# A change to a kernel

A Trainium2 kernel in raw Bass. Each change is traced through the code before it is run; then its result is given, and at the end why.

## The inputs

From the reference program:

~~~python
kernel_name = 'mk_seq_preln_d2_jaxref_r8_31c526'
~~~

The reference program's inputs, by name, type and shape:

~~~text
L0_attn_x: float32 [2, 1024, 128]
L0_attn_Wq: float32 [128, 128]
L0_attn_bq: float32 [128]
L0_attn_Wk: float32 [128, 128]
L0_attn_bk: float32 [128]
L0_attn_Wv: float32 [128, 128]
L0_attn_bv: float32 [128]
L0_attn_Wo: float32 [128, 128]
L0_attn_bo: float32 [128]
L0_ffn_w_gate: float32 [352, 128]
L0_ffn_w_up: float32 [352, 128]
L0_ffn_w_down: float32 [128, 352]
L1_attn_log_A: float32 [128, 32]
L1_attn_B_w: float32 [32, 128]
L1_attn_B_b: float32 [32]
L1_attn_C_w: float32 [32, 128]
L1_attn_C_b: float32 [32]
L1_attn_D_skip: float32 [128]
L1_attn_dt_w: float32 [128, 128]
L1_attn_dt_b: float32 [128]
L1_ffn_gate_w: float32 [128, 8]
L1_ffn_w1: float32 [8, 128, 512]
L1_ffn_b1: float32 [8, 512]
L1_ffn_w2: float32 [8, 512, 128]
L1_ffn_b2: float32 [8, 128]
~~~

## The kernel

This version passes the check below. Parts that the changes do not touch are left out, as marked.

~~~python
from contextlib import ExitStack
import numpy as np
import concourse.bass as bass
from concourse import mybir
F32 = mybir.dt.float32
BF16 = mybir.dt.bfloat16
F32R = mybir.dt.float32r
I32 = mybir.dt.int32
ALU = mybir.AluOpType
ACT = mybir.ActivationFunctionType
AX = mybir.AxisListType
P = 128
# ... lines 13 to 17 left out
BANK = 512
# ... lines 19 to 21 left out
HD = D // HEADS
QUAD = 4
PASSES = BATCH * HEADS // QUAD
QC = QUAD * HD
KT = SEQ // P
PARTS = 3
PROD = PARTS * PARTS * HD
ROWS = 96
ATT_SCALE = 1.0 / float(np.sqrt(np.float32(HD)))
VW = 16
STEPS = 2 * KT
MAX_TILES = 2
PASS_TILES = QUAD * KT
LEAD = 22
SETS = 3
BELOW = float(np.nextafter(np.float32(1.0), np.float32(0.0)))
EXP_BITS = 0x7F800000
HALF_BIT = 0x00400000
PAIRS = TILES // 2
FFN = 352
PEEL = 12
RING = 4
QB = 16
NSTATE = 32
ROUNDS = NSTATE // RING
TURNED_FROM = 3
EXPERTS = 8
HIDDEN = 512
HT = HIDDEN // P
UNITS = 2 * CHUNKS
WF = 6 * D + FFN
QMAX = 4 * FFN
def build_kernel(nc, i, out):
    ctx = ExitStack()
    def sb(name, shape, dt=F32):
        return ctx.enter_context(nc.sbuf_tensor(name, shape, dt))
    def sem(name):
        return ctx.enter_context(nc.semaphore(name))
    with ctx:
        ps = ctx.enter_context(nc.psum_tensor("ps", [P, 8, BANK], F32))
        x = sb("x", [P, TILES, D])
        xc = sb("xc", [P, TILES, D])
        sq = sb("sq", [P, TILES, D])
        xt = sb("xt", [P, TOKENS])
        ident = sb("ident", [P, P])
        stat = sb("stat", [P, 4, TILES])
        zero = sb("zero", [P, 2])
        none_b = sb("none_b", [P, 2], BF16)
        expo = sb("expo", [P, TILES])
        wf = sb("wf", [P, WF])
        wfq = sb("wfq", [P, WF])
        wgu_t = sb("wgu_t", [P, 2, FFN])
        wd_t = sb("wd_t", [P, 3, D])
        wdt = sb("wdt", [P, D])
        wbc = sb("wbc", [P, 2, D])
        cols = sb("cols", [P, 4])
        log_a = sb("log_a", [P, NSTATE])
        sel = sb("sel", [P, NSTATE])
        sel_b = sb("sel_b", [P, NSTATE], BF16)
        wgate = sb("wgate", [P, EXPERTS])
        b1r = sb("b1r", [EXPERTS * HT, P])
        b2 = sb("b2", [EXPERTS, D])
        tri = sb("tri", [P, EXPERTS, EXPERTS])
        ssm_t = sb("ssm_t", [P, 3, D])
        b1t = sb("b1t", [P, (EXPERTS + 2) * HT])
        b1_now = sb("b1_now", [P, 2, HT])
        phase = ExitStack()
        def sb(name, shape, dt=F32):
            return phase.enter_context(nc.sbuf_tensor(name, shape, dt))
        w4 = sb("w4", [P, 4, D])
        perm = sb("perm", [P, 2, P])
        cos = sb("cos", [P, SEQ])
        sin = sb("sin", [P, SEQ])
        rot = sb("rot", [P, 2, 3, BANK])
        rest = sb("rest", [P, 2, BANK])
        parts = sb("parts", [P, CHUNKS, PARTS, BANK], BF16)
        fill = sb("fill", [4 * (ROWS - PROD), 2, 2 * BANK], BF16)
        stacks = [[sb(f"{w}{n}", [ROWS, 2, QUAD, BANK], BF16) for w in ("qs", "ks")] for n in reversed(range(SETS))][::-1]
        qs, ks = ([pair[n] for pair in stacks] for n in range(2))
        qm, km = ([sb(f"{w}{n}", [P, 2, BANK], BF16) for n in range(SETS)] for w in ("qm", "km"))
        prob = sb("prob", [P, 8, BANK])
        vq = [sb(f"vq{n}", [P, KT, QUAD, VW]) for n in range(SETS)]
        v = sb("v", [P, PASSES, KT, QC])
        wt = sb("wt", [P, 6, D])
        bqk = sb("bqk", [P, 2])
        bperm = sb("bperm", [P, 2, 2])
        bv_all = sb("bv_all", [P, D])
        bo_all = sb("bo_all", [P, D])
        nmax = sb("nmax", [P, 2, 16])
        nmax_k = sb("nmax_k", [P, 2, 2, QUAD, 4])
        nmax_p = sb("nmax_p", [P, 32], BF16)
        nmax_t = sb("nmax_t", [P, 2, 32], BF16)
        o_sb = sb("o_sb", [P, 2, BANK])
        den = sb("den", [P, BATCH, HEADS * SEQ // P])
        rden = sq[:].rearrange("p (b t) c -> p b (t c)", b=BATCH)
        num = sb("num", [P, TOKENS])
        phase.close()
        fx = sb("fx", [P, 2, QMAX])
        fe = sb("fe", [P, 2, QMAX])
        fblk = sb("fblk", [P, 2, 3, QMAX // QB])
        hid = sb("hid", [P, 2, QMAX])
        hid_q = sb("hid_q", [P, 2, QMAX])
        hid_t = sb("hid_t", [P, 3, BANK])
        gu = sb("gu", [P, 2, 2, QMAX])
        phase.close()
        cbr = sb("cbr", [P, RING, SEQ])
        abar = sb("abar", [P, RING, SEQ])
        hst = sb("hst", [P, RING, SEQ])
        hc = sb("hc", [P, RING, SEQ])
        dtx = sb("dtx", [P, TOKENS])
        ln_u = sb("ln_u", [P, SEQ])
        a_neg = sb("a_neg", [P, NSTATE])
        dt = sb("dt", [P, TOKENS])
        zt = sb("zt", [P, TOKENS])
        bc32 = sb("bc32", [P, 2, TOKENS])
        bcp = sb("bcp", [P, TOKENS], BF16)
        dtb = sb("dtb", [P, 2, KT, D])
        dtxt = sb("dtxt", [P, BATCH, KT, D])
        bt = sb("bt", [P, BATCH, KT, NSTATE])
        phase.close()
        w12 = [t[:, 0:2 * HIDDEN].rearrange("p (m c) -> p m c", c=HIDDEN) for t in (wf, wfq)]
        w12_h = sb("w12_h", [P, 2, 2, HIDDEN], F32R)
        w12_l = sb("w12_l", [P, 2, 2, HIDDEN], F32R)
        xh = sb("xh", [P, TOKENS], F32R)
        xl = sb("xl", [P, TOKENS], F32R)
        act_t = sb("act_t", [P, 2, HT, BANK])
        act_h = sb("act_h", [P, 2, HT, BANK], F32R)
        act_l = sb("act_l", [P, 2, HT, BANK], F32R)
        gate = sb("gate", [P, 2, TOKENS])
        term = sb("term", [P, BANK])
        acc = sb("acc", [P, TOKENS])
        lg = sb("lg", [P, TILES, EXPERTS])
        gt = sb("gt", [P, TILES, EXPERTS, EXPERTS])
        eq = sb("eq", [P, TILES, EXPERTS, EXPERTS])
        rank = sb("rank", [P, TILES, EXPERTS])
        is01 = sb("is01", [P, 2, TILES, EXPERTS])
        top = sb("top", [P, 6, TILES])
        comb = sb("comb", [P, TILES, EXPERTS])
        comb_t = sb("comb_t", [EXPERTS, TOKENS])
        phase.close()
        q_dram = nc.dram_tensor("q_dram", (PASSES, 2, PARTS, QC, BANK), BF16, kind="Internal").ap()
        k_dram = nc.dram_tensor("k_dram", (PASSES, 2, PARTS, QC, BANK), BF16, kind="Internal").ap()
        o_dram = nc.dram_tensor("o_dram", (PASSES, P, SEQ), F32, kind="Internal").ap()
        c_dram = nc.dram_tensor("c_dram", (EXPERTS, TOKENS), F32, kind="Internal").ap()
        s_dram = nc.dram_tensor("s_dram", (BATCH, NSTATE, SEQ), F32, kind="Internal").ap()
# ... lines 167 to 176 left out
        s_v1 = sem("s_v1")
# ... lines 178 to 192 left out
        s_qk = [sem(f"s_qk{n}") for n in range(SETS)]
# ... lines 194 to 198 left out
        s_st = sem("s_st")
        s_exp = sem("s_exp")
        s_pv = sem("s_pv")
# ... lines 202 to 226 left out
        s_w34 = sem("s_w34")
        s_dtw_ps = sem("s_dtw_ps")
        s_dtw = sem("s_dtw")
        s_zps = sem("s_zps")
        s_z = sem("s_z")
        s_e = sem("s_e")
        s_u = sem("s_u")
        s_ln = sem("s_ln")
        s_dt = sem("s_dt")
        s_bp = sem("s_bp")
        s_bp2 = sem("s_bp2")
        s_bp3 = sem("s_bp3")
        s_rest3 = sem("s_rest3")
        s_bc = sem("s_bc")
        s_a = sem("s_a")
        s_abar = sem("s_abar")
        s_bb = sem("s_bb")
        s_dxt_ps = sem("s_dxt_ps")
        s_dxt = sem("s_dxt")
        s_dtb = sem("s_dtb")
        s_tdb = sem("s_tdb")
        s_c_out = [sem(f"s_c_out{n}") for n in range(BATCH)]
        s_c = [sem(f"s_c{n}") for n in range(RING)]
        s_dbx = sem("s_dbx")
        s_scan = sem("s_scan")
        s_hc = sem("s_hc")
        s_y3 = sem("s_y3")
        s_selb = sem("s_selb")
        s_lgps = sem("s_lgps")
        s_diff = sem("s_diff")
        s_ediff = sem("s_ediff")
        s_comb = sem("s_comb")
        s_combt_ps = sem("s_combt_ps")
        s_combt = sem("s_combt")
        s_b2 = sem("s_b2")
        s_l1 = sem("s_l1")
        s_gelu = sem("s_gelu")
        s_l2 = sem("s_l2")
        s_moe = sem("s_moe")
        s_acc = sem("s_acc")
        s_mstep = sem("s_mstep")
        s_xh = sem("s_xh")
        s_xl = sem("s_xl")
        s_w_h = sem("s_w_h")
        s_w_l = sem("s_w_l")
        s_act_h = sem("s_act_h")
        s_act_l = sem("s_act_l")
        s_term = sem("s_term")
        s_comb_out = sem("s_comb_out")
        s_gate = [sem(f"s_gate{n}") for n in range(2)]
        s_back = sem("s_back")
        s_final = sem("s_final")
        block = ctx.enter_context(nc.Block())
        count = {"dve": 0, "pool": 0}
        def dve_step(ins):
            count["dve"] += 1
            ins.then_inc(s_v1, 1)
            nc.vector.wait_ge(s_v1, count["dve"])
        def pool_step(ins):
            count["pool"] += 1
            ins.then_inc(s_p1, 1)
# ... lines 288 to 293 stand in the diff
            return m >= TURNED_FROM and (m % 4 != 2 if m < 12 else m % 3 != 0)
        def turned_before(m):
            return sum(turned(j) for j in range(m))
        BT_BANK = (6, 4)
        Z_BANK, B_BANK, C_BANK = (3, 3, 4, 6), (2, 2, 7, 4), (1, 1, 5, 7)
        def norm_dve_a(k, h):
            a, b = h * TILES // 2, (h + 1) * TILES // 2
            dve_step(nc.vector.tensor_reduce(stat[:, 0, a:b], x[:, a:b, :], AX.X, ALU.add))
            dve_step(nc.vector.tensor_scalar(stat[:, 1, a:b], stat[:, 0, a:b], 1.0 / D, None, ALU.mult))
            if k % 2:
                nc.vector.wait_ge(s_turned, 4 * k)
            nc.vector.tensor_tensor(xc[:, a:b, :], x[:, a:b, :], bc(stat[:, 1, a:b], D),
                                    ALU.subtract).then_inc(s_centred, 1)
        def norm_dve_var(k, h):
            a, b = h * TILES // 2, (h + 1) * TILES // 2
            nc.vector.wait_ge(s_squared, 2 * k + h + 1)
            nc.vector.tensor_reduce(stat[:, 2, a:b], sq[:, a:b, :], AX.X, ALU.add).then_inc(s_var, 1)
        def norm_dve_scale(k, h):
            a, b = h * TILES // 2, (h + 1) * TILES // 2
            u = 2 * k + h
            nc.vector.wait_ge(s_rstd, u + 1)
            nc.vector.wait_ge(s_centred, u + 1)
            nc.vector.tensor_tensor(xc[:, a:b, :], xc[:, a:b, :], bc(stat[:, 3, a:b], D),
                                    ALU.mult).then_inc(s_normed, 1)
        def norm_dve_b(k, h):
            norm_dve_var(k, h)
            norm_dve_scale(k, h)
        def norm_act(k, h):
            a, b = h * TILES // 2, (h + 1) * TILES // 2
            u = 2 * k + h
            nc.scalar.wait_ge(s_centred, u + 1)
            if k:
                nc.scalar.wait_ge(s_var, u - 1)
            if k == 2:
                nc.scalar.wait_ge(s_turned, 4 * k + 2 * (h - 1))
            nc.scalar.activation(sq[:, a:b, :], xc[:, a:b, :], ACT.Square).then_inc(s_squared, 1)
        def norm_pool(k, h):
            a, b = h * TILES // 2, (h + 1) * TILES // 2
            u = 2 * k + h
            nc.gpsimd.wait_ge(s_var, u + 1)
            if k:
                nc.gpsimd.wait_ge(s_normed, u - 1)
            pool_step(nc.gpsimd.tensor_scalar(stat[:, 3, a:b], stat[:, 2, a:b], 1.0 / D, EPS, ALU.mult, ALU.add))
            nc.gpsimd.tensor_tensor(stat[:, 3, a:b], stat[:, 3, a:b], expo[:, a:b], ALU.pow).then_inc(s_rstd, 1)
        def turn_pe(k, g, bank=None):
            bank = g if bank is None else bank
            nc.tensor.wait_ge(s_normed, 2 * k + g // 2 + 1)
            if k:
                nc.tensor.wait_ge(s_xt, 4 * (k - 1) + g + 1)
            for j in range(4):
                mm = nc.tensor.transpose(ps[:, bank, j * P:(j + 1) * P], xc[:, 4 * g + j, :], ident[:])
            mm.then_inc(s_turned, 1)
        def turn_act(k, g, bank=None):
            bank = g if bank is None else bank
            nc.scalar.wait_ge(s_turned, 4 * k + g + 1)
            if k == 2:
                nc.scalar.wait_ge(s_gu, PAIRS * (1 + g // 2))
            if k == 3:
                nc.scalar.wait_ge(s_skip, BATCH)
            nc.scalar.activation(xt[:, g * BANK:(g + 1) * BANK], ps[:, bank, :], ACT.Copy).then_inc(s_xt, 1)
        X_PIECE = (1, 4)
        HID_PIECE = (2, 3, 5, 6)
        def blocks(ap):
            return ap.rearrange("p (b k) -> p b k", k=QB)
        def x_half(t, h):
            return t[:, 8 * h:8 * h + 8, :].rearrange("p t c -> p (t c)")
        def quant(n, src, dst, ready, free=None, scaled=None, before_last=None, reduced=None):
            w = src.shape[1]
            blk = fblk[:, n % 2, :, 0:w // QB]
            q, e = fx[:, n % 2, 0:w], fe[:, n % 2, 0:w]
            nc.vector.wait_ge(*ready)
            if n >= 2:
                nc.vector.wait_ge(s_quant, n - 1)
            dve_step(nc.vector.tensor_reduce(blk[:, 0], blocks(src), AX.X, ALU.max, apply_absolute_value=True))
            dve_step(nc.vector.tensor_scalar(blk[:, 1], blk[:, 0], 1.0 / 6.0, 1e-12, ALU.mult, ALU.max))
            dve_step(nc.vector.reciprocal(blk[:, 2], blk[:, 1]))
            if reduced:
                reduced()
            dve_step(nc.vector.scalar_tensor_tensor(blocks(q), blocks(src), BELOW, bc(blk[:, 2], QB), ALU.mult, ALU.mult))
            if scaled:
                scaled()
            dve_step(nc.vector.tensor_scalar(e.bitcast(I32), q.bitcast(I32), EXP_BITS, HALF_BIT,
                                             ALU.bitwise_and, ALU.bitwise_or))
            dve_step(nc.vector.tensor_scalar(e, e, 1.5, 2.0 ** 22, ALU.max, ALU.mult))
            dve_step(nc.vector.tensor_tensor(q, q, e, ALU.add))
            dve_step(nc.vector.tensor_tensor(q, q, e, ALU.subtract))
            if before_last:
                before_last()
            if free:
                nc.vector.wait_ge(*free)
            nc.vector.tensor_tensor(blocks(dst), blocks(q), bc(blk[:, 1], QB), ALU.mult).then_inc(s_quant, 1)
        N_CONST = 6 + 4 + 2
        N_W34 = 3 + 16 + 6
        LOADS = 16 * (2 * (PARTS + 1) + 1)
        HEAD_LOADS = 16 * 2 * 3 * QUAD
        @block.sync
        def _(sp):
            xv = i["L0_attn_x"].rearrange("b (t p) c -> p (b t) c", p=P)
            for h in range(2):
                sp.dma_start(x[:, 8 * h:8 * h + 8, :], xv[:, 8 * h:8 * h + 8, :]).then_inc(s_x[h], 16)
            sp.dma_start(ident[:], i["ident"]).then_inc(s_const, 16)
            for n, w in enumerate(("Wq", "Wk", "Wv", "Wo")):
                sp.dma_start(w4[:, n, :], i["L0_attn_" + w]).then_inc(s_const, 16)
            sp.dma_start(perm[:], i["perm"].rearrange("n p c -> p n c")).then_inc(s_const, 16)
            for n, b in enumerate(("bq", "bk")):
                sp.dma_start(bqk[:, n:n + 1], i["L0_attn_" + b].rearrange("(p o) -> p o", o=1)).then_inc(s_const, 16)
            sp.dma_start(cos[:], i["cos"]).then_inc(s_const, 16)
            sp.dma_start(sin[:], i["sin"]).then_inc(s_const, 16)
            for b, t in (("bv", bv_all), ("bo", bo_all)):
                sp.dma_start(t[:], i["L0_attn_" + b].rearrange("(o c) -> o c", o=1).to_broadcast([P, D])).then_inc(s_const, 16)
            sp.wait_ge(s_fill, 1)
            for n in range(SETS):
                for k, t in enumerate((qs[n], ks[n])):
                    sp.dma_start(t[PROD:ROWS].rearrange("n f (a h) t -> n (f a) (h t)", h=2), fill[:, k]).then_inc(s_set, 16)
            sp.wait_ge(s_wfz, 1)
            for n, w in enumerate(("gate", "up")):
                src = i["L0_ffn_w_" + w]
                sp.dma_start(wf[:, 3 * n * D:(3 * n + 2) * D].rearrange("p (t c) -> p t c", c=D),
                             src[0:2 * P].rearrange("(t p) c -> p t c", p=P)).then_inc(s_wf, 16)
                sp.dma_start(wf[0:FFN - 2 * P, (3 * n + 2) * D:(3 * n + 3) * D], src[2 * P:FFN]).then_inc(s_wf, 16)
            sp.dma_start(wf[:, 6 * D:WF], i["L0_ffn_w_down"]).then_inc(s_wf, 16)
            col = lambda name: i["L1_attn_" + name].rearrange("(p o) -> p o", o=1)
            sp.dma_start(wdt[:], i["L1_attn_dt_w"]).then_inc(s_w34, 16)
            sp.dma_start(cols[:, 0:1], col("dt_b")).then_inc(s_w34, 16)
            sp.dma_start(cols[:, 3:4], col("D_skip")).then_inc(s_w34, 16)
            for n in range(4):
                rows = slice(NSTATE * n, NSTATE * (n + 1))
                for m, w in enumerate("BC"):
                    sp.dma_start(wbc[rows, m], i[f"L1_attn_{w}_w"]).then_inc(s_w34, 16)
                    sp.dma_start(cols[rows, 1 + m:2 + m], col(w + "_b")).then_inc(s_w34, 16)
            sp.dma_start(log_a[:], i["L1_attn_log_A"]).then_inc(s_w34, 16)
            sp.dma_start(sel[:], i["sel"]).then_inc(s_w34, 16)
            sp.dma_start(wgate[:], i["L1_ffn_gate_w"]).then_inc(s_w34, 16)
            sp.dma_start(b1r[:], i["L1_ffn_b1"].rearrange("e (h p) -> (e h) p", p=P)).then_inc(s_w34, 16)
            sp.dma_start(b2[:], i["L1_ffn_b2"]).then_inc(s_w34, 16)
            sp.dma_start(tri[:], i["tri"]).then_inc(s_w34, 16)
            def store_parts(u):
                c, kind = divmod(u, 2)
                sp.wait_ge(s_part3, u + 1)
                dst = (q_dram, k_dram)[kind]
                for g in range(QUAD):
                    sp.dma_start(dst[4 * (c // 2) + g, c % 2].rearrange("n c t -> c n t"),
                                 parts[QC * g:QC * g + QC, u % CHUNKS]).then_inc(s_parts_out[u % CHUNKS], 16)
            def load_heads(it, p, f):
                for h in range(QUAD):
                    q, k = (t[bass.ds(it, 1), f].rearrange("o n (d h) t -> (o n d) h t", h=QUAD)[0:2 * HD, h]
                            for t in (q_dram, k_dram))
                    sp.dma_start(km[p][32 * h:32 * h + 32, f], k.unsqueeze(0).to_broadcast([2, 2 * HD, BANK])).then_inc(s_qm[p], 16)
                    for a in range(2):
                        sp.dma_start(qm[p][32 * h + 16 * a:32 * h + 16 * a + 16, f],
                                     q[HD * a:HD * a + HD].unsqueeze(0).to_broadcast([2, HD, BANK])).then_inc(s_qm[p], 16)
            def load(it, p):
                for f in range(2):
                    sp.dma_start(qs[p][0:PROD, f], q_dram[bass.ds(it, 1), f].rearrange(
                        "o n (d h) t -> (o n d) (h t)", h=QUAD).unsqueeze(1).to_broadcast([PARTS * HD, PARTS, QUAD * BANK])).then_inc(s_qk[p], 16)
                    for a in range(PARTS):
                        sp.dma_start(ks[p][HD * PARTS * a:HD * PARTS * (a + 1), f], k_dram[bass.ds(it, 1), f].rearrange(
                            "o n (d h) t -> d (o n) (h t)", h=QUAD)).then_inc(s_qk[p], 16)
                sp.dma_start(qs[p][PROD:PROD + 2], fill[0:16, 0, 0:BANK]).then_inc(s_qk[p], 16)
            def store_maxima(it, p, half):
                sp.wait_ge(s_nmax, 2 * it + half + 1)
                for z in range(4):
                    sp.dma_start(
                        qs[p][PROD:PROD + 2, half].rearrange("n h (q t) -> n (h q) t", t=P)[:, :, 32 * z:32 * z + 32],
                        nmax_t[32 * z:32 * z + 32, half, :]).then_inc(s_nrow[half], 16)
            def store_out(it, half):
                sp.wait_ge(s_o, 2 * it + half + 2)
                sp.dma_start(o_dram[bass.ds(it, 1), :, half * BANK:(half + 1) * BANK].rearrange("o r t -> (o r) t"),
                             o_sb[:, half, :]).then_inc(s_o_out[half], 16)
            for u in range(CHUNKS):
                store_parts(u)
            for n in range(CHUNKS):
                sp.wait_ge(s_parts_out[n], 16 * QUAD)
            sp.wait_ge(s_set, 16 * 2 * SETS)
            load(0, 0)
            load(1, 1)
            load_heads(1, 1, 0)
            store_maxima(0, 0, 0)
            load_heads(1, 1, 1)
            load(2, 2)
            def one_pass(it, p, more, again=None, meanwhile=None):
                store_maxima(it, p, 1)
                if it + 2 < PASSES:
                    for f in range(2):
                        load_heads(it + 2, (p + 2) % SETS, f)
                if it == 0:
                    for u in range(CHUNKS, 2 * CHUNKS):
                        store_parts(u)
                    for n in range(CHUNKS):
                        sp.wait_ge(s_parts_out[n], 16 * QUAD * 2)
                store_out(it, 0)
                if more:
                    store_maxima(it + 1, (p + 1) % SETS, 0)
                if meanwhile:
                    meanwhile()
                store_out(it, 1)
                if again is not None:
                    sp.wait_ge(s_pv, STEPS * (it + 1))
                    load(again, p)
            def load_out(b):
                sp.wait_ge(s_o_out[0], 16 * (4 * b + 4 + 1))
                sp.wait_ge(s_o_out[1], 16 * (4 * b + 4 + 1))
                rows = o_dram[4 * b:4 * b + 4].rearrange("q (h r) t -> (q h) r t", r=32)
                sp.dma_start(den[:, b], rows[:, HD]).then_inc(s_od[b], 16)
                sp.dma_start(num[:, b * SEQ:(b + 1) * SEQ], rows[:, 0:HD]).then_inc(s_num, 16)
            def load_denominators(b):
                sp.wait_ge(s_rden, b + 1)
                sp.dma_start(r_dram[b].rearrange("h (c t) -> (h c) t", c=P // HEADS), den[:, b]).then_inc(s_od[b], 16)
                sp.wait_ge(s_od[b], 32)
                sp.dma_start(rden[:, b], r_dram[b].unsqueeze(1).to_broadcast([HEADS, HD, SEQ])).then_inc(s_num, 16)
                sp.wait_ge(s_num, 32 * (b + 1))
                sp.sem_inc(s_ready, 1)
            for it in range(PASSES):
                one_pass(it, it % SETS, it < PASSES - 1, it + SETS if it + SETS < PASSES else None,
                         {4: lambda: load_out(0), 5: lambda: load_denominators(0)}.get(it))
            load_out(1)
            load_denominators(1)
            def load_expert(e, p):
                sp.dma_start(w12[p][:, 0], i["L1_ffn_w1"][bass.ds(e, 1)].rearrange("o c h -> c (o h)")).then_inc(s_w12[p], 16)
                sp.dma_start(w12[p][:, 1].rearrange("p (t c) -> p t c", c=D),
                             i["L1_ffn_w2"][bass.ds(e, 1)].rearrange("o (t p) c -> p (o t) c", p=P)).then_inc(s_w12[p], 16)
            def load_gate(e, p):
                sp.dma_start(gate[:, p], c_dram[bass.ds(e, 1)].to_broadcast([P, TOKENS])).then_inc(s_gate[p], 16)
# ... lines 517 to 553 left out
        def _(pool):
            nc.gpsimd.memset(zero[:], 0.0)
            nc.gpsimd.memset(none_b[:], 0.0)
            nc.gpsimd.memset(fill[:, 0], 0.0)
            nc.gpsimd.memset(fill[:, 1], 1.0).then_inc(s_fill, 1)
# ... lines 559 to 562 left out
            for n in range(SETS):
                ins = nc.gpsimd.memset(vq[n][:], 1.0)
# ... lines 565 to 570 left out
            for u in range(2 * CHUNKS):
# ... lines 572 to 575 left out
                nc.gpsimd.tensor_tensor(rest[:, b], rot[:, b, 2], parts[:, u % CHUNKS, 0], ALU.subtract).then_inc(s_rest, 1)
# ... lines 577 to 579 left out
            def values(it, p):
                nc.gpsimd.tensor_copy(vq[p][:, :, :, 0:HD], v[:, bass.ds(it, 1)].rearrange(
# ... lines 582 to 585 left out
            with pool.Fori(1, PASSES // SETS) as r:
                for p in range(SETS):
                    pool.wait_ge(s_pv, STEPS * (SETS * (r - 1) + p + 1))
                    values(SETS * r + p, p)
            for p in range(PASSES % SETS):
                pool.wait_ge(s_pv, STEPS * (SETS * (PASSES // SETS - 1) + p + 1))
# ... lines 592 to 597 left out
                m = NSTATE * b + n
                pool.wait_ge(s_scan, m + 1)
                pool.wait_ge(s_c[slot], 16 * (NSTATE // RING * b + turn + 1))
                if not (isinstance(m, int) and m < RING):
                    pool.wait_ge(s_y3, m - RING + 1)
                nc.gpsimd.tensor_tensor(hc[:, slot], hst[:, slot], cbr[:, slot], ALU.mult).then_inc(s_hc, 1)
            def outflows(b, k):
                for n in range(RING):
                    outflow(b, RING * k + n, n, k)
            pool.wait_ge(s_normed, 6)
            for b in range(BATCH):
                pool.wait_ge(s_dt, 2 * (b + 1))
                if b == 0:
                    outflows(0, 0)
                with pool.Fori(0 if b else 1, ROUNDS) as k:
                    outflows(b, k)
            def split_weights(e, p):
                pool.wait_ge(s_w12[p], 16 * (e + 2 - p))
                nc.gpsimd.tensor_tensor(w12_h[:, p], w12[p], zero[:].unsqueeze(2).to_broadcast([P, 2, HIDDEN]),
                                        ALU.subtract).then_inc(s_w_h, 1)
                pool.wait_ge(s_w_h, e + 1)
                nc.gpsimd.tensor_tensor(w12_l[:, p], w12[p], w12_h[:, p].bitcast(F32), ALU.subtract).then_inc(s_w_l, 1)
            pool.wait_ge(s_hc, BATCH * NSTATE)
            norm_pool(3, 0)
            pool.wait_ge(s_rstd, 7)
            split_weights(0, 0)
            pool.wait_ge(s_w_l, 1)
            norm_pool(3, 1)
            pool.wait_ge(s_rstd, 8)
            split_weights(1, 1)
            with pool.Fori(1, EXPERTS // 2) as k:
                for p in range(2):
                    split_weights(2 * k + p, p)
        @block.scalar
        def _(act):
            for h in range(2):
                norm_act(0, h)
            act.wait_ge(s_wt_ps, 1)
            nc.scalar.activation(wt[:, 0:4, :], ps[:, 4, :], ACT.Copy).then_inc(s_wt, 1)
            nc.scalar.activation(wt[:, 4:6, :], ps[:, 5, 0:2 * D], ACT.Copy).then_inc(s_wt, 1)
            nc.scalar.activation(bperm[:], ps[:, 5, 2 * D:2 * D + 4].rearrange("p (n k) -> p n k", k=2), ACT.Copy).then_inc(s_wt, 1)
            def second_part(u):
                act.wait_ge(s_rest, u + 1)
                nc.scalar.activation(parts[:, u % CHUNKS, 1], rest[:, u % 2], ACT.Copy).then_inc(s_part2, 1)
            turn_act(0, 0)
            turn_act(0, 1)
            for u in range(2 * CHUNKS):
                b = u % 2
                act.wait_ge(s_rope, u + 1)
                if u >= CHUNKS:
                    act.wait_ge(s_parts_out[u % CHUNKS], 16 * QUAD)
                nc.scalar.activation(parts[:, u % CHUNKS, 0], rot[:, b, 2], ACT.Copy).then_inc(s_part1, 1)
                if u:
                    second_part(u - 1)
                if u == 2:
                    turn_act(0, 2)
                    turn_act(0, 3)
            second_part(2 * CHUNKS - 1)
            def one_pass(it, first, between={}):
                for s in range(STEPS):
                    if s in between:
# ... lines 659 to 668 stand in the diff
                evacuate(it, 1)
            def evacuate(it, half):
                act.wait_ge(s_pv, STEPS * it + KT * (half + 1))
                act.wait_ge(s_o_out[half], 16 * (it + 1))
                nc.scalar.activation(o_sb[:, half], ps[:, 7], ACT.Copy).then_inc(s_o, 1)
            for half in range(2):
                act.sem_inc(s_o_out[half], 16)
            with act.Fori(0, PASSES // SETS) as r:
                for p in range(SETS):
                    one_pass(SETS * r + p, 4 * STEPS * p)
            one_pass(PASSES - 2, 0)
            def turned_weights():
                act.wait_ge(s_wft_ps, 1)
                nc.scalar.activation(wgu_t[:], ps[:, 1:3, 0:FFN], ACT.Copy).then_inc(s_wft, 1)
                nc.scalar.activation(wd_t[:, 0:2], ps[:, 3, 0:2 * D].rearrange("p (t c) -> p t c", c=D), ACT.Copy).then_inc(s_wft, 1)
                nc.scalar.activation(wd_t[0:FFN - 2 * P, 2], ps[0:FFN - 2 * P, 3, 2 * D:3 * D], ACT.Copy).then_inc(s_wft, 1)
            def turned_x(g, bank):
                act.wait_ge(s_turned, 4 + g + 1)
                act.wait_ge(s_v_ps, 4)
                nc.scalar.activation(xt[:, g * BANK:(g + 1) * BANK], ps[:, bank, :], ACT.Copy).then_inc(s_xt, 1)
            def turned_hidden(g):
                for j in range(3):
                    rows = min(P, FFN - j * P)
                    act.wait_ge(s_ht_ps, 3 * g + j + 1)
                    if g:
                        act.wait_ge(s_down, g)
                    nc.scalar.activation(hid_t[0:rows, j], ps[0:rows, 4 + j], ACT.Copy).then_inc(s_ht, 1)
            def evacuated(p):
                g, m = divmod(p, 2)
                w = slice(m * 2 * FFN, (m + 1) * 2 * FFN)
                if g >= 2:
                    act.wait_ge(s_hid, 2 * g - 2)
                act.wait_ge(s_gu, 2 * p + 1)
                nc.scalar.activation(gu[:, g % 2, 0, w].rearrange("p (t c) -> p t c", c=FFN), ps[:, 0:2, 0:FFN],
                                     ACT.Silu).then_inc(s_silu, 1)
                act.wait_ge(s_gu, 2 * p + 2)
                nc.scalar.activation(gu[:, g % 2, 1, w].rearrange("p (t c) -> p t c", c=FFN), ps[:, 2:4, 0:FFN],
                                     ACT.Copy).then_inc(s_silu, 1)
            one_pass(PASSES - 1, 4 * STEPS, {
                8: lambda: norm_act(1, 0),
                13: turned_weights})
            turned_x(0, 0)
            turned_x(1, 1)
            for p in range(4):
                evacuated(p)
            turned_hidden(0)
            norm_act(1, 1)
            turned_hidden(1)
            turned_x(2, 4)
            turned_x(3, 5)
            def z_projected(c):
                w = slice(c * BANK, (c + 1) * BANK)
                act.wait_ge(s_zps, 3 * c + 1)
                nc.scalar.activation(zt[:, w], ps[:, Z_BANK[c]], ACT.Identity, bias=cols[:, 0:1]).then_inc(s_z, 1)
            def softplus_exp(b):
                w = slice(b * SEQ, (b + 1) * SEQ)
                act.wait_ge(s_z, 2 * (b + 1))
                nc.scalar.activation(dt[:, w], zt[:, w], ACT.Abs).then_inc(s_e, 1)
                act.wait_ge(s_e, 2 * b + 1)
                nc.scalar.activation(dt[:, w], dt[:, w], ACT.Exp, scale=-1.0).then_inc(s_e, 1)
            def first_parts(b):
# ... lines 730 to 742 left out
            def factors(m):
# ... lines 744 to 746 left out
                nc.scalar.activation(abar[:, m % RING], dt[:, b * SEQ:(b + 1) * SEQ], ACT.Exp,
# ... lines 748 to 783 left out
            nc.scalar.activation(a_neg[:], log_a[:], ACT.Exp).then_inc(s_a, 1)
# ... lines 785 to 852 left out
            nc.scalar.activation(top[:, 3], top[:, 2], ACT.Exp).then_inc(s_ediff, 1)
# ... lines 854 to 871 left out
        def _(dve):
# ... lines 873 to 882 left out
            for u in range(2 * CHUNKS):
# ... lines 884 to 889 left out
                nc.vector.scalar_tensor_tensor(rot[:, b, 0], ps[:, 4 + 2 * b], bperm[:, 0, kind:kind + 1],
                                               cos[:, t0:t0 + BANK], ALU.add, ALU.mult)
                ins = nc.vector.scalar_tensor_tensor(rot[:, b, 1], ps[:, 5 + 2 * b], bperm[:, 1, kind:kind + 1],
# ... lines 893 to 895 left out
                nc.vector.tensor_tensor(rot[:, b, 2], rot[:, b, 0], rot[:, b, 1], ALU.add).then_inc(s_rope, 1)
# ... lines 897 to 1170 left out
        def _(pe):
# ... lines 1172 to 1184 left out
                    turn_pe(0, 2)
                    turn_pe(0, 3)
                c, kind = divmod(u, 2)
                pe.wait_ge(s_xt, c + 1)
                if u >= 2:
                    pe.wait_ge(s_rope_read, u - 1)
                for n in range(2):
                    mm = nc.tensor.matmul(ps[:, 4 + 2 * (u % 2) + n], wt[:, 2 * kind + n, :],
                                          xt[:, c * BANK:(c + 1) * BANK], start=True, stop=True)
                mm.then_inc(s_proj, 1)
            for g in range(4):
                pe.wait_ge(s_xt, 4)
                for j in range(4):
                    t = 4 * g + j
                    mm = nc.tensor.matmul(ps[:, g, j * P:(j + 1) * P], xt[:, t * P:(t + 1) * P], wt[:, 4, :],
                                          start=True, stop=True)
                mm.then_inc(s_v_ps, 1)
            def score_half(it, p, t, kk):
                half, h, q = t // 16, t % 16 // 4, t % 4
                if kk == 0 and not (isinstance(it, int) and it == 0 and t < 2):
                    pe.wait_ge(s_max, 32 * it + t - 1)
                mm = nc.tensor.matmul(ps[:, 2 * (t % 2) + kk], qs[p][:, half, h, q * P:(q + 1) * P],
                                      ks[p][:, kk, h, :], start=True, stop=True)
                if kk == 1:
                    mm.then_inc(s_score, 1)
            def score_pair(it, p, u):
                half, qt, kk, pair = u // 16, u % 16 // 4, u % 4 // 2, u % 2
                pe.wait_ge(s_max, 32 * it + u - 1)
                for n in range(2):
                    rows = slice(32 * (2 * pair + n), 32 * (2 * pair + n + 1))
                    mm = nc.tensor.matmul(ps[:, 2 * pair + n], qm[p][rows, half, qt * P:(qt + 1) * P],
                                          km[p][rows, kk, :], start=True, stop=True)
                mm.then_inc(s_score, 1)
            def tiles_ahead(it, p, s, more):
                for n in range(MAX_TILES):
                    t = LEAD + MAX_TILES * s + n
                    if t < PASS_TILES:
                        yield it, p, t
                    elif more:
                        yield it + 1, (p + 1) % SETS, t - PASS_TILES
            def one_pass(it, p, first, more, loads=None, between={}):
                for s in range(STEPS):
                    if s in between:
                        between[s]()
                    half, kt = divmod(s, KT)
                    if kt == 0:
                        pe.wait_ge(s_nrow[half], 64 * (it + 1))
                    if more and LEAD + MAX_TILES * s == PASS_TILES:
                        pe.wait_ge(s_qm[(p + 1) % SETS], HEAD_LOADS * loads)
                    if s == 0:
                        pe.wait_ge(s_qk[p], LOADS * loads)
                    todo = list(tiles_ahead(it, p, s, more))
                    for j in range(QUAD):
                        n = 4 * s + j
                        if n >= 3:
                            pe.wait_ge(s_exp, 4 * STEPS * it + n - 2)
                        nc.tensor.matmul(ps[:, 4 + (first + n) % 3], ks[p][:, kt // 4, j, kt % 4 * P:(kt % 4 + 1) * P],
                                         qs[p][:, half, j, :], start=True, stop=True).then_inc(s_st, 1)
                        for tile in todo[len(todo) * j // 4:len(todo) * (j + 1) // 4]:
                            if tile[0] == 0:
                                score_half(*tile, 0)
# ... lines 1246 to 1253 stand in the diff
                if s == 0:
                    pe.wait_ge(s_vq, it + 1)
                if kt == 0:
# ... lines 1257 to 1263 stand in the diff
            pe.wait_ge(s_v, 4)
            for t in range(LEAD):
                score_half(0, 0, t, 0)
                score_half(0, 0, t, 1)
            for it in range(PASSES - 1):
                one_pass(it, it % SETS, 4 * STEPS * it, True, it // SETS + 1)
            def project_out(b):
                pe.wait_ge(s_att, b + 1)
                if b:
                    pe.wait_ge(s_exp, 4 * STEPS * PASSES)
                for g in (2 * b, 2 * b + 1):
                    for j in range(4):
                        t = 4 * g + j
                        mm = nc.tensor.matmul(ps[:, 4 * b + g % 2, j * P:(j + 1) * P], num[:, t * P:(t + 1) * P], wt[:, 5, :],
                                              start=True, stop=True)
                    mm.then_inc(s_y, 1)
            def turn_weights():
                pe.wait_ge(s_quant, 1)
                pe.wait_ge(s_res, 2)
                for n in range(2):
                    for j in range(3):
                        rows = min(P, FFN - j * P)
                        nc.tensor.transpose(ps[:, 1 + n, j * P:j * P + rows], wfq[0:rows, (3 * n + j) * D:(3 * n + j + 1) * D],
                                            ident[0:rows, 0:rows])
                for j in range(3):
                    rows = min(P, FFN - j * P)
                    mm = nc.tensor.transpose(ps[0:rows, 3, j * D:(j + 1) * D], wfq[:, 6 * D + j * P:6 * D + j * P + rows], ident[:])
                mm.then_inc(s_wft_ps, 1)
            def turn_x(g, bank):
                for j in range(4):
                    mm = nc.tensor.transpose(ps[:, bank, j * P:(j + 1) * P], sq[:, 4 * g + j, :], ident[:])
                mm.then_inc(s_turned, 1)
            def gate_up(p):
                if p % 4 == 0:
                    pe.wait_ge(s_xt, 4 + p // 2 + 2)
                for n in range(2):
                    if p:
                        pe.wait_ge(s_silu, 2 * p - 1 + n)
                    for t in range(2):
                        mm = nc.tensor.matmul(ps[:, 2 * n + t, 0:FFN], xt[:, (2 * p + t) * P:(2 * p + t + 1) * P],
                                              wgu_t[:, n, :], start=True, stop=True)
                    mm.then_inc(s_gu, 1)
            def turn_hidden(g):
                pe.wait_ge(s_quant, HID_PIECE[g] + 1)
                for j in range(3):
                    rows = min(P, FFN - j * P)
                    if g:
                        pe.wait_ge(s_ht, 3 * g - 3 + j + 1)
                    for t in range(4):
                        mm = nc.tensor.transpose(ps[0:rows, 4 + j, t * P:(t + 1) * P],
                                                 hid_q[:, g % 2, t * FFN + j * P:t * FFN + j * P + rows], ident[:])
                    mm.then_inc(s_ht_ps, 1)
            def down(g):
                pe.wait_ge(s_ht, 3 * g + 3)
                if g:
                    pe.wait_ge(s_res, 4 + g)
                else:
                    pe.wait_ge(s_o, 2 * PASSES + 1)
                for t in range(4):
                    for j in range(3):
                        rows = min(P, FFN - j * P)
# ... lines 1325 to 1332 left out
            one_pass(PASSES - 1, 1, 4 * STEPS, False, PASSES // SETS + 1, between={6: lambda: project_out(0), 12: turn_weights})
# ... lines 1334 to 1355 left out
            def project(c):
                pe.wait_ge(s_xt, 8 + c // 2 * 2 + 2)
                for n, bank in enumerate((Z_BANK[c], B_BANK[c], C_BANK[c])):
                    if c in (1, 3):
                        if (c, n) == (1, 0):
                            pe.wait_ge(s_z, 1)
                        elif c == 1:
                            pe.wait_ge(s_bc, n)
                        elif n == 1:
                            pe.wait_ge(s_z, 3)
                        elif n == 2:
# ... lines 1367 to 1380 left out
            def fill(m):
# ... lines 1382 to 1431 left out
            fill(0)
            fill(1)
            turn_dtx(0)
            turn_b(0)
            fill(2)
# ... lines 1437 to 1439 left out
            fill(3)
            project(2)
            fill(4)
            project(3)
            for m in range(LAG + 1, BATCH * NSTATE):
                if m == NSTATE:
                    pe.wait_ge(s_bp3, 2)
                fill(m)
# ... lines 1448 to 1541 left out
def constants():
# ... lines 1543 to 1547 left out
    order = np.arange(P).reshape(HEADS // QUAD, QUAD, HD).transpose(0, 2, 1).ravel()
# ... lines 1549 to 1576 left out
~~~

## The check

Each version is built for the chip and then run in the instruction-level simulator with its race detector on. The run must end, and the outputs must be finite and agree with the reference within bounds. A version can fail by a data race, a semaphore race, a deadlock, NaN or inf, wrong values, a read of memory that it has not written, or a refusal by the build. The simulator fills memory that was never written with NaN and refuses most reads of bytes that still belong to an earlier tile. The race detector takes semaphore waits and drains, with what follows from them, as order. Queue order serves between TensorE's matmuls and transposes, except in the row-tile case below; on another engine it does not order a compute instruction's write after an earlier compute instruction's read, whatever the distance. It also counts as data races, when nothing orders them, two engines on one PSUM bank and 32-partition quadrant, reads included; two matmuls from different row tiles of one tiling mode into one bank and quadrant; and two Pool instructions in which different Q7 cores both read or both write the same 16 partitions, the cores being counted from each operand's start partition. A wait on an engine's compute instruction covers its earlier compute instructions. Most reads of SBUF or PSUM bytes last written under another tensor's name are refused, padding included.

## Change 1, to the kernel above

~~~diff
--- before.py
+++ after.py
@@ -288,6 +288,9 @@
             nc.gpsimd.wait_ge(s_p1, count["pool"])
         def bc(ap2, n):
             return ap2.unsqueeze(2).to_broadcast([ap2.shape[0], ap2.shape[1], n])
+        def prob_at(n):
+            n = n % 12
+            return prob[:, n] if n < 8 else rot[:, (n - 8) // 3, (n - 8) % 3]
         def inflow_ps(m):
             return ps[:, 2 * (m % 2):2 * (m % 2) + 2, :]
         def turned(m):
@@ -659,10 +662,10 @@
                         between[s]()
                     for j in range(4):
                         n = 4 * s + j
-                        if j == 0 and s >= 2:
-                            act.wait_ge(s_pv, STEPS * it + s - 1)
+                        if j == 0 and s >= 3:
+                            act.wait_ge(s_pv, STEPS * it + s - 2)
                         act.wait_ge(s_st, 4 * STEPS * it + n + 1)
-                        nc.scalar.activation(prob[:, n % 8], ps[:, 4 + (first + n) % 3], ACT.Exp,
+                        nc.scalar.activation(prob_at(n), ps[:, 4 + (first + n) % 3], ACT.Exp,
                                              scale=ATT_SCALE).then_inc(s_exp, 1)
                     if s == KT:
                         evacuate(it, 0)
@@ -1246,8 +1249,10 @@
                                 score_half(*tile, 1)
                             else:
                                 score_pair(*tile)
-                        if s >= 1 and j == (QUAD - 1 if todo else QUAD - 2):
+                        if s >= 2 and s % 2 == 0 and j == (QUAD - 1 if todo else QUAD - 2):
+                            products(it, p, s - 2)
                             products(it, p, s - 1)
+                products(it, p, STEPS - 2)
                 products(it, p, STEPS - 1)
             def products(it, p, s):
                 half, kt = divmod(s, KT)
@@ -1257,7 +1262,7 @@
                     pe.wait_ge(s_o, 2 * it + half + 1)
                 pe.wait_ge(s_exp, 4 * STEPS * it + 4 * s + 4)
                 for j in range(QUAD):
-                    mm = nc.tensor.matmul(ps[32 * j:32 * j + VW, 7], vq[p][:, kt, j, :], prob[:, (4 * s + j) % 8],
+                    mm = nc.tensor.matmul(ps[32 * j:32 * j + VW, 7], vq[p][:, kt, j, :], prob_at(4 * s + j),
                                           start=(kt == 0), stop=(kt == KT - 1))
                 mm.then_inc(s_pv, 1)
             pe.wait_ge(s_qk[0], LOADS)
~~~

### Trace

1. The hunks, in order.
   - Hunk 1 adds `prob_at(n)`: n mod 12, slots 0..7 in `prob`, slots 8, 9, 10 in `rot[:, 0, 0..2]`, slot 11 in `rot[:, 1, 0]`.
   - Hunk 2 (ScalarE): the slot-reuse wait becomes `s >= 3` with `s_pv >= STEPS*it + s - 2`; the Exp writes `prob_at(n)`.
   - Hunk 3 (TensorE): products run two steps at a time, at even `s >= 2`, with `STEPS-2` and `STEPS-1` after the loop.
   - Hunk 4 (TensorE): products read `prob_at(4*s+j)`.

2. Sizes. `BANK` is 512. `rows = o_dram[4*b:4*b+4]` gives 4 passes per batch, so `PASSES` is 8 and `HEADS` is 16 with `D` = 128, `HD` = 8, `SEQ` = 1024, `KT` = 8, `STEPS` = 16. Each `rot` piece is [128, 512] fp32, 2048 bytes, the same shape and dtype as a `prob` slot. ScalarE may write SBUF and TensorE may read it as moving operand, so the operand is legal.

3. Is slot reuse right within a pass? Step s uses slots 4s..4s+3 mod 12, last used by step s-3. Products through s-3 mean a count of s-2. At s = 3 the wait is `s_pv >= 16*it + 1`; at s = 8 it is +6; at s = 15 it is +13. All match `s - 2`.

4. Is reuse right across passes? 64 mod 12 is 4, so step 15 (n = 60..63) uses slots 0..3, and so does step 0 of the next pass. Steps 0..2 have no `s_pv` wait. However `evacuate(it, 1)` closes each ScalarE pass with `act.wait_ge(s_pv, STEPS * it + KT * (half + 1))`, which is 16*(it+1), so all products are done. Closed.

5. Does the pairing deadlock? ScalarE at s = 3 needs product 0, issued by TensorE at s = 2 after n = 11, whose own wait is `s_exp >= 9`; step 2 has no `s_pv` wait. At s = 5 product 2 is needed, issued at s = 4 after n = 19, which needs `s_exp` 17, met by step 4. At s = 6 product 3 is needed, issued in the same pair. At s = 15, products through 12 are needed; 12 and 13 are issued at s = 14. In the last pass from s = 5 `todo` is empty and the pair follows j = 2; it needs `s_exp` 4s, and n = 4s+2 already waited for that. No cycle.

6. Does the half boundary hold? `evacuate(it, 0)` comes after the exps of s = 8 and needs `s_pv` 16*it+8, products 6 and 7, issued at s = 8. Product 8 comes at s = 10 and waits `s_o >= 2*it + 2`, which that evacuation gives. Bank 7 is therefore not overwritten while it is read. The score banks 4..6 keep their `n - 2` wait, and the last product of a pass still waits for all 64 exps.

7. Is `rot` free of its first use when pass 0 step 2 writes it? ScalarE waited `s_rope` 8, so VectorE's rotation instructions are complete. `second_part(7)` waited `s_rest` 8, so Pool's reads of `rot[:, b, 2]` are complete. ScalarE's own earlier read of `rot[:, 0, 2]` at u = 6 is not ordered by queue position alone. Pool's `rest` instruction reads `parts[:, ..., 0]`, which that Copy writes, so Pool must be ordered after `s_part1`; the line itself is left out, but the passing version needs it. Through `s_rest` this orders the Exp after the Copy. Closed.

8. Who else holds the bytes of `rot` later? `rot` is allocated on `phase`, and `phase.close()` is followed by `fx`, `fe`, `fblk` from the same base. Offsets from that base: `w4` 2048, `perm` 1024, `cos` 4096, `sin` 4096, total 11264, so `rot` spans 11264..23552. `fx` is 2*1408*4 = 11264 bytes, so `fe` spans 11264..22528. `fe` therefore lies on `rot`: `fe[:, 0]` on 11264..16896, covering slots 8 and 9 and most of slot 10; `fe[:, 1]` on 16896..22528, covering slot 11 at 17408..19456. Until now `rot` was dead after the projections, so the aliasing cost nothing.

9. Is `fe` written while the attention passes still run? `turn_weights` sits in `between={6: ..., 12: turn_weights}` of pass 7 and begins `pe.wait_ge(s_quant, 1)`. So `quant(0)` must run to its end before TensorE enters step 12 of the last pass. The weights are `WF` = 6*128 + 352 = 1120 columns, so `e` is 4480 bytes at 11264..15744: slots 8, 9 and part of 10. VectorE writes it with the `EXP_BITS` instruction, then again with `tensor_scalar(e, e, 1.5, ...)`, and reads it twice more.

10. Does anything order those accesses against the exps? In pass 7 ScalarE writes slots 8..11 at steps 2, 5, 8, 11 and 14, and TensorE reads them in the products. Inside `quant` the printed waits are `ready`, `s_quant` for n >= 2, `free` and its own `dve_step`s. None names `s_pv` or `s_exp`; `free` comes only before the last instruction, after the uses of `e`. ScalarE's step 11 waits on `s_pv` and `s_st` only, and TensorE meets `s_quant` only at step 12. `norm_act(1, 0)` at step 8 waits `s_centred`, which could order later exps if `quant(0)` came first on VectorE, but would do nothing for steps 2 and 5 or the earlier passes.

11. Could the call site close it? The VectorE call order and the argument hooks are left out. A maximum's `s_score` wait could cover some products by chance, but both sides of every slot use would have to be covered, in a version written when `rot` was dead. The next quantisation, n = 1, takes a half of x, 1024 columns, and uses `fe[:, 1]` at 16896..20992, over slot 11. It depends on the second normalisation, whose `norm_act(1, 0)` is at ScalarE step 8, so it can fall beside slot 11's uses at steps 11 and 14, again with no printed wait on products.

12. Weighing. The ring arithmetic, pairing and first use of `rot` hold. The fault is the later aliasing: VectorE's scratch `fe` occupies bytes that ScalarE's exps and TensorE's products now use to the end of pass 7. Overwritten probabilities could also show as a refused read under another name or as wrong values, but unordered writes from two engines are met first. The forecast is a data race on the bytes of `rot` and `fe`.

Verdict before the run: it fails with a data race (chance of passing: 4 in 100).

### Result

The version failed with a data race.

~~~text
RaceCondition: Single-core race (core 0)
WRITE(fe) without proper synchronization with prior op WRITE(rot) which is Activation instruction #521, but this WRITE is only synchronized with Activation instructions through #520.
Prior Instruction I-2176 : ACT Activation wait:S[s_st]>=481 out=[dt.float32@rot_set:[[3072, 128], [1, 512]]] in=[dt.float32@ps_set+2048:[[4096, 128], [1, 512]], 0, 0.3535533966440824, 0] func=ActivationFunctionType.Exp  update:S[s_exp]++1
Current Instruction I-3980 : DVE TensorScalarPtr out=[dt.int32@fe_set:[[2816, 128], [1, 1120]]] in=[dt.int32@fx_set:[[2816, 128], [1, 1120]], 2139095040, 4194304] op0=AluOpType.bitwise_and reverse0=False op1=AluOpType.bitwise_or reverse1=False apply_transpose=False is_tensor_scalar_addr=False is_scalar_tensor_tensor=False is_tensor_tensor_scan=False negate_second_output=False  update:S[s_v1]++1
~~~

## Trying a fix

Steps 8 to 10 found it. `s_st>=481` is 448 + 33: pass 7, n = 32, step 8, slot 8, offset 0 of `rot`. I-3980 is the `EXP_BITS` write of `fe`, 1120 columns wide, synchronised only through Activation #520. `rot` needs bytes clear of `fe`.

~~~diff
--- before.py
+++ after.py
@@ -93,5 +93,4 @@
         cos = sb("cos", [P, SEQ])
         sin = sb("sin", [P, SEQ])
-        rot = sb("rot", [P, 2, 3, BANK])
         rest = sb("rest", [P, 2, BANK])
         parts = sb("parts", [P, CHUNKS, PARTS, BANK], BF16)
@@ -100,4 +99,5 @@
         qs, ks = ([pair[n] for pair in stacks] for n in range(2))
         qm, km = ([sb(f"{w}{n}", [P, 2, BANK], BF16) for n in range(SETS)] for w in ("qm", "km"))
+        rot = sb("rot", [P, 2, 3, BANK])
         prob = sb("prob", [P, 8, BANK])
         vq = [sb(f"vq{n}", [P, KT, QUAD, VW]) for n in range(SETS)]
~~~

`rot` moves to 93184..105472, above `gu`'s end at 75840; the total and everything from `prob` on stay put. `fe` and `fblk` now cover `rest` and `parts`, last used in pass 0. `hid`, `hid_q` and `gu` meet `fill` and the stacks, but likely only past the last product. The risk is a left-out early writer in a later phase, or a fault this race hid. Chance of passing: 87 in 100.

The patched version passed the check.

The run confirms that with `rot` out of `fe`'s reach the race is gone and no other fault shows; it was not run on a chip. The patch cures the fault and keeps the whole change: no wait, byte or overlap is given up. That `hid` and `hid_q` come late rested on left-out lines. In later phases `zt` and `bc32`, and then `gate`, `term` and `acc`, now share `rot`'s new bytes; their order after it rests partly on left-out lines, and the check passes there.

## Why change 1 failed

The rule comes from the code (shared bytes, no wait) and from the Trainium skill's overview: engines synchronise only through semaphores, and unsynced access to one memory is a real hazard. In the passing kernel `rot` was dead after the projections, long before `quant` wrote `fe`; `prob_at` keeps it live to the end of the last pass.

On a chip probabilities could be overwritten (not run).

The trace in hindsight. The forecast was right, and by the real cause. Steps 8 to 10 decided it.

Step 10 is false in one clause: `norm_act(1, 0)` "would do nothing for steps 2 and 5 or the earlier passes". That holds for its wait on `s_centred`, but not for the whole call, whose Square increments `s_squared`, on which `norm_dve_var` waits. The message has the VectorE write synchronised with ScalarE through #520, likely that Square, and a wait covers earlier instructions, so those Exp writes are ordered; the first uncovered one is n = 32 at step 8.

The result settles step 11's doubt whether the left-out call site closes the race: it does not. Step 11's second suspicion, `fe[:, 1]` over slot 11, rested on left-out lines and no run reported it; the patched version lacks that overlap, since all of `rot` lies above `fe`.

To carry over. When a change gives a dead buffer a new, longer use, lay out in bytes what later allocations share its addresses, and find the waits, direct or through other engines, that order their first write after the new last uses on every engine; where there are none, add them or move the buffer clear.
